# Gated cross-attention followed by a routed mixture-of-experts FFN with shared experts

A Trainium2 kernel in raw Bass, and a series of changes to it. Each change is traced through the code, then its result is given.

The kernel is written as one program per engine. `phase1` pipelines 32 batches over steps -3 to 32: at step s it loads and projects batch s+3 (`bl`), makes V for s+2 (`bv`), row maxima for s+1 (`bm`), exponentials and products for s (`be`), and the output for s-1 (`bf`). Each step has 16 slots that the tensor, vector and scalar engines each walk in their own program order, and hooks passed to `phase1` run ahead of a given step. PSUM banks such as `D0`, `D1` and `D2` serve several uses within a step, and buffers of a batch rotate by three. Counting semaphores order all engines and DMAs. `phase2` then runs the FFN over seven token groups, with hi and lo float32r halves of weights and activations.

## The inputs

The reference program's inputs, by name, type and shape:

~~~text
x: float32 [32, 100, 256]
ctx_1024: float32 [32, 361, 256]
g_xattn: float32 [1]
g_ffn: float32 [1]
L0_xattn_Wq: float32 [256, 256]
L0_xattn_bq: float32 [256]
L0_xattn_Wk: float32 [256, 256]
L0_xattn_bk: float32 [256]
L0_xattn_Wv: float32 [256, 256]
L0_xattn_bv: float32 [256]
L0_xattn_Wo: float32 [256, 256]
L0_xattn_bo: float32 [256]
L0_ffn_gate_weight: float32 [8, 256]
L0_ffn_gate_bias: float32 [8]
L0_ffn_up_weights: float32 [8, 128, 256]
L0_ffn_down_weights: float32 [8, 256, 128]
L0_ffn_shared_up_weight: float32 [512, 256]
L0_ffn_shared_down_weight: float32 [256, 512]
~~~

## The kernel

This version passes the check below. Parts that the changes do not touch are left out, as marked.

~~~python
from contextlib import ExitStack
import concourse.bass as bass
from concourse import mybir
F32 = mybir.dt.float32
BF16 = mybir.dt.bfloat16
F32R = mybir.dt.float32r
ALU = mybir.AluOpType
ACT = mybir.ActivationFunctionType
AX_X = mybir.AxisListType.X
B, SQ, SK, E = 32, 100, 361, 256
H, D = 16, 16
CI = E // 128
TOK = B * SQ
NE, HID, SHARED = 8, 128, 512
NJ = NE + SHARED // HID
EPS = 1e-5
SCALE = float(D) ** -0.5
ROUTED_SCALE = 2.5
K_PARTS = (0, 1, 2, 0, 1, 0)
Q_PARTS = (0, 0, 0, 1, 1, 2)
ROWS = 6 * D
MROWS = ROWS + 2
KT = 121
KSTEP = 120
NT = 3
HPU = 4
UNITS = H // HPU * NT
DV = 2 * D
GT = 4
TILES = TOK // 128
GROUPS = -(-TILES // GT)
SETS = NE + 1
LN_STATS, LN_NORM, LN_T = 3, 4, 5
K_AT, X_AT, Q_AT, SUM_AT, DIV_AT, ATT_AT, OUT_AT, KR_AT = (0, 3), 5, 7, 2, 3, 6, 8, 5
ROUTER_OPS = 19
def unit(u):
    return u // NT, u % NT
def upto(per, b, extra=0):
    n = per * b + extra
    return min(n, per * B) if isinstance(n, int) else n
def wait(eng, sem, value):
    if not (isinstance(value, int) and value <= 0):
        eng.wait_ge(sem, value)
class At:
    def __init__(self, k, c):
        self.k, self.c = k, c
        self.buf = c % 3
        self.round = k + c // 3
        self.n = k * 3 + c
    def __add__(self, d):
        return At(self.k, self.c + d)
def build(nc, x, ctx_t, g_x, g_f, wq, bq, wk, bk, wv, bv, wo, bo, gate_t, gate_b, up_t, down_t, sup_t, sdown_t, out):
    kscr = nc.dram_tensor("kscr", [B, 3, E, SK], BF16, kind="Internal").ap()
    qscr = nc.dram_tensor("qscr", [B, 3, E, SQ], BF16, kind="Internal").ap()
    x2scr = nc.dram_tensor("x2scr", [TOK, E], F32, kind="Internal").ap()
    with ExitStack() as ctx:
        def sb(name, shape, dt=F32):
            return ctx.enter_context(nc.sbuf_tensor(name, shape, dt))
        def sem(name):
            return ctx.enter_context(nc.semaphore(name))
        psum = ctx.enter_context(nc.psum_tensor("psum", [128, 8, 512], F32))
# ... lines 62 to 107 left out
        with ExitStack() as early:
            def sb1(name, shape, dt=F32):
                return early.enter_context(nc.sbuf_tensor(name, shape, dt))
# ... lines 111 to 120 left out
        big = sb("big", [128, 2, GT, NE, NE])
        weights_in = sem("weights_in")
        consts = sem("consts")
        ffn_weights_in = sem("ffn_weights_in")
        made = sem("made")
        fills = sem("fills")
        gates_ready = sem("gates_ready")
        gbo_ready = sem("gbo_ready")
# ... lines 129 to 162 left out
        N_WEIGHTS, N_CONST, N_FFN = 6 * 16, 8 * 16, 4 * 16
        ROW_BANK, SCORE_BANK, PV_BANK, D0, D1, D2 = (0, 1), (2, 3), 4, 5, 6, 7
        LN_BANK, LOGIT_BANK, UP_BANK, DOWN_BANK = 0, 1, (2, 3), (4, 6)
        def phase1(eng, do, before={}):
            def edge(s):
                before.get(s, lambda: None)()
                do(*(At((s + d) // 3, (s + d) % 3) if 0 <= s + d < B else None for d in (3, 2, 1, 0, -1)))
            loops = (B - 4) // 3 + 1
            for s in range(-3, 3):
                edge(s)
            with eng.Fori(1, loops - 1) as k:
                for c in range(3):
                    do(*(At(k, c + d) for d in (3, 2, 1, 0, -1)))
            for s in range(3 * (loops - 1), B + 1):
                edge(s)
        def first_of(g):
            return (0, 2)[g] if isinstance(g, int) and g < 2 else g * GT - 3
        def tiles_of(g):
            return g + 2 if isinstance(g, int) and g < 2 else GT
        def phase2(eng, ffn):
            ffn((0, 0, 0), (1, 1, 0))
            ffn((1, 1, 0), (2, 0, 1))
            with eng.Fori(0, 2) as k:
                ffn((k * 2 + 2, 0, k + 1), (k * 2 + 3, 1, k + 1))
                ffn((k * 2 + 3, 1, k + 1), (k * 2 + 4, 0, k + 2))
            ffn((6, 0, 3), None)
        FIRST_SLOTS = {3: 0, 7: 1}
        def slots_left(g):
            return range(len(FIRST_SLOTS) if isinstance(g, int) and g == 0 else 0, NJ)
        block = ctx.enter_context(nc.Block())
        @block.sync
        def _(sp):
            def load_consts():
                sp.dma_start(wv_s[:], wv.rearrange("(c p) n -> p c n", p=128)).then_inc(consts, 16)
                for n, g in enumerate((g_x, g_f)):
                    sp.dma_start(g_raw[:, n:n + 1], g.partition_broadcast(128)).then_inc(consts, 16)
                for dst, src in (
                    (wo_s, wo.rearrange("(c p) n -> p c n", p=128)),
                    (bv_s, bv.partition_broadcast(SQ)), (bo_s, bo.partition_broadcast(SQ)),
                    (gb_s, gate_b.partition_broadcast(128)),
                    (gate_s, gate_t.rearrange("(c p) n -> p c n", p=128)),
                ):
                    sp.dma_start(dst[:], src).then_inc(consts, 16)
            def load_ffn_weights():
                for dst, src, n in (
                    (up_s[:, :, 0:SHARED], sup_t, 128), (up_s[:, :, SHARED:], up_t, 128),
                    (down_s[:, 0:SHARED // HID, :], sdown_t, HID), (down_s[:, SHARED // HID:, :], down_t, HID),
                ):
                    sp.dma_start(dst, src.rearrange("(c p) n -> p c n", p=n)).then_inc(ffn_weights_in, 16)
            def load_ahead(b):
                wait(sp, v_mm, NT * (b.n - 2))
                sp.dma_start(ctxt[:, b.buf], ctx_t[b.n].rearrange("(c p) n -> p c n", p=128)).then_inc(ctx_in[b.buf], 16)
                wait(sp, xn_ready, b.n - 2)
                sp.dma_start(xl[:, b.buf], x[bass.ds(b.n * SQ, SQ), :]).then_inc(xl_in[b.buf], 16)
            def step(bl, bv, bm, be, bf):
                if bl is not None and not (isinstance(bl.n, int) and bl.n + 1 >= B):
                    load_ahead(bl + 1)
# ... lines 220 to 232 left out
                if bl is not None:
# ... lines 234 to 236 left out
                    sp.dma_start(qscr[bl.n].rearrange("r (a p) q -> p r a q", p=128), qp[:, bl.buf]).then_inc(qscr_out[bl.buf], 16)
                if bf is not None:
                    sp.wait_ge(x2_ready, bf.n + 1)
                    sp.dma_start(x2scr[bass.ds(bf.n * SQ, SQ), :], x2[:, bf.buf]).then_inc(x2_out[bf.buf], 16)
                if bm is not None:
                    sp.wait_ge(mrow_ready, bm.n + 1)
# ... lines 243 to 246 left out
            def group_of(v, whole, g):
                if isinstance(g, int) and g < 2:
                    return whole[first_of(g) * 128:(first_of(g) + tiles_of(g)) * 128, :].rearrange("(t p) e -> p t e", p=128)
                return v[g - 2]
            def load_group(g, p, k):
                sp.dma_start(xin2[:, p, 0:tiles_of(g)], group_of(x2_v, x2scr, g)).then_inc(ln_in[p], 16)
            def load_first():
                for i in range(3):
                    sp.wait_ge(x2_out[i], 16 * len(range(i, -(-tiles_of(0) * 128 // SQ), 3)))
                load_group(0, 0, 0)
            def ffn(now, ahead):
                g, p, k = now
                if ahead:
                    load_group(*ahead)
                sp.wait_ge(acc_ready, (g + 1) * SETS)
                sp.dma_start(group_of(out_v, out, g), y[:, p, 0:tiles_of(g)]).then_inc(y_out[p], 16)
            load_ahead(At(0, 0))
            for dst, src in ((wk_s, wk), (wq_s, wq)):
                sp.dma_start(dst[:], src.rearrange("(c p) n -> p c n", p=128)).then_inc(weights_in, 16)
            for half in range(2):
                for dst, src in ((bk_s, bk), (bq_s, bq)):
                    sp.dma_start(dst[:, half:half + 1], src.rearrange("(a p o) -> a p o", p=128, o=1)[half]).then_inc(weights_in, 16)
            load_consts()
            phase1(sp, step, {1: load_ffn_weights, B - 3: load_first})
            for i in range(3):
                sp.wait_ge(x2_out[i], 16 * len(range(i, B, 3)))
            phase2(sp, ffn)
            for p in range(2):
                sp.wait_ge(y_out[p], 16 * len(range(p, GROUPS, 2)))
        @block.gpsimd
        def _(gp):
            nc.gpsimd.memset(ident[:], 0.0).then_inc(made, 1)
            nc.gpsimd.memset(lower[:], 1.0).then_inc(made, 1)
            gp.wait_ge(made, 2)
            nc.gpsimd.affine_select(out=ident[:], in_=ident[:], compare_op=ALU.not_equal, fill=1.0, base=0,
                                    pattern=[[-1, 128]], channel_multiplier=1).then_inc(made, 1)
            nc.gpsimd.affine_select(out=lower[:], in_=lower[:], compare_op=ALU.is_gt, fill=0.0, base=0,
                                    pattern=[[1, NE], [-1, NE]], channel_multiplier=0).then_inc(made, 1)
            def make_rstd(mv, ve, rs, rows, n, inp, mid, outp, count):
                gp.wait_ge(inp, count)
                nc.gpsimd.tensor_tensor(ve, mv, eps_s[0:rows, 0:n], ALU.add).then_inc(mid, 1)
                gp.wait_ge(mid, count)
                nc.gpsimd.tensor_tensor(rs, ve, half_neg[0:rows, 0:n], ALU.pow).then_inc(outp, 1)
            gp.wait_ge(fills, 1)
            gp.wait_ge(made, 4)
            nc.gpsimd.memset(ks[0][ROWS:MROWS], 1.0).then_inc(made, 1)
            gp.wait_ge(made, 5)
            def step(bl, bv, bm, be, bf):
                if bl is not None:
                    b = bl.buf
                    make_rstd(meanvar[:, b, 1:2], vareps[:, b:b + 1], rstd[:, b:b + 1], SQ, 1,
                              meanvar_ready, vareps_ready, rstd_ready, bl.n + 1)
                if bf is not None:
                    gp.wait_ge(att0_ready, bf.n + 1)
                    wait(gp, att_t_mm, bf.n)
                    nc.gpsimd.tensor_tensor(att[:], att0[:], bv_s[:], ALU.add).then_inc(att_ready, 1)
                if bl is not None:
# ... lines 304 to 313 left out
                if be is not None:
# ... lines 315 to 317 left out
                    nc.gpsimd.tensor_tensor(xb[:, be.buf], xr[:, be.buf], gbo[:], ALU.add).then_inc(xb_ready, 1)
            def ln(g, p, k, part):
                n = tiles_of(g)
                if part == "norm":
                    make_rstd(meanvar2[:, p, 0:n, 1], vareps2[:, p, 0:n], rstd2[:, p, 0:n], 128, n,
                              t_meanvar, t_vareps, t_rstd, g + 1)
                elif part in range(n):
                    at = slice(part * 128, (part + 1) * 128)
                    gp.wait_ge(t_xhi, first_of(g) + part + 1)
                    nc.gpsimd.tensor_tensor(xlo[:, p, :, at], xraw[:, :, at], xhi[:, p, :, at],
                                            ALU.subtract).then_inc(t_xlo, 1)
            def square_lo(g, p, k, j):
                n = tiles_of(g) * 128
                gp.wait_ge(hi_ready, g * NJ + j + 1)
                nc.gpsimd.tensor_tensor(sq_lo[:, j % 3, 0:n], sq[:, j % 2, 0:n], sq_hi[:, j % 3, 0:n],
                                        ALU.subtract).then_inc(lo_ready, 1)
            def ffn(now, ahead):
                for j in range(NJ):
# ... lines 336 to 339 left out
                    if ahead and j == LN_STATS:
                        ln(*ahead, "norm")
                    if ahead and 0 <= j - LN_T < GT:
                        ln(*ahead, j - LN_T)
            phase1(gp, step, {0: lambda: gp.wait_ge(gbo_ready, 1),
                              B - 2: lambda: ln(0, 0, 0, "norm"),
                              B - 1: lambda: [ln(0, 0, 0, t) for t in range(tiles_of(0))]})
            for j in range(2):
                square_lo(0, 0, 0, j)
            phase2(gp, ffn)
        @block.scalar
        def _(act):
            act.wait_ge(weights_in, N_WEIGHTS)
            def make_gates():
                act.wait_ge(consts, N_CONST)
                nc.scalar.activation(g_tanh[:], g_raw[:], ACT.Tanh).then_inc(gates_ready, 1)
            def exp_unit(be, i):
                act.wait_ge(score_mm, UNITS * be.n + i + 1)
                wait(act, pv_mm, UNITS * (be.n - 1) + i + 1)
                nc.scalar.activation(probs[0:KT, i], psum[0:KT, SCORE_BANK[i % 2], 0:HPU * SQ], ACT.Exp,
                                     scale=SCALE).then_inc(exp_ready, 1)
# ... lines 361 to 363 left out
                if done is not None:
                    ins.then_inc(done, 1)
            def step(bl, bv, bm, be, bf):
                for i in range(H):
                    if not (bl or bv or bm or be) and i in FIRST_SLOTS:
                        slot((0, 0, 0), (1, 1, 0), FIRST_SLOTS[i])
                    if be is not None and 2 <= i < 2 + UNITS:
                        exp_unit(be, i - 2)
                    if bl is not None and i in K_AT:
                        half = K_AT.index(i)
                        act.wait_ge(k_mm, 2 * bl.n + half + 1)
                        wait(act, kp_ready, bl.n)
                        wait(act, kscr_out[bl.buf], bl.round * 16)
                        split_first(kf[:, half], kp[:, bl.buf, 0, half], psum[:, (D0, D1)[half], 0:SK],
                                    bk_s[:, half:half + 1], k_ready)
                    if bl is not None and i == X_AT:
                        act.wait_ge(xnt_mm, bl.n + 1)
                        wait(act, q_mm, bl.n)
                        nc.scalar.activation(xnt[:], psum[:, D2, 0:CI * SQ].rearrange("p (c q) -> p c q", c=CI),
                                             ACT.Copy).then_inc(xnt_ready, 1)
                    if bf is not None and i == ATT_AT:
                        act.wait_ge(att_t_mm, bf.n + 1)
                        wait(act, o_mm, bf.n)
                        nc.scalar.activation(att_t[:], psum[:, D0, 0:CI * SQ].rearrange("p (c q) -> p c q", c=CI),
                                             ACT.Copy).then_inc(att_t_ready, 1)
                    if bl is not None and i == Q_AT:
                        act.wait_ge(q_mm, bl.n + 1)
                        wait(act, qp_ready, bl.n)
                        wait(act, qscr_out[bl.buf], bl.round * 16)
                        for half in range(2):
                            split_first(qf[:, half], qp[:, bl.buf, 0, half], psum[:, D2, half * SQ:(half + 1) * SQ],
                                        bq_s[:, half:half + 1], q_ready if half else None)
                if be is not None:
                    act.wait_ge(pv_mm, UNITS * (be.n + 1))
                    wait(act, pvt_mm, be.n)
                    nc.scalar.activation(pvt[:], psum[:, PV_BANK, 0:HPU * SQ], ACT.Copy).then_inc(pvt_ready, 1)
                if bv is not None:
                    for t in range(NT):
                        act.wait_ge(v_mm, NT * bv.n + t + 1)
                        wait(act, pv_mm, UNITS * (bv.n - 2))
                        nc.scalar.activation(vs[0:KT, bv.buf, t, :, 0:D],
                                             psum[0:KT, (D2, D1, D2)[t], 0:E].rearrange("p (h d) -> p h d", h=H),
                                             ACT.Copy).then_inc(v_ready, 1)
            def split_up():
                for i in range(3):
                    act.wait_ge(kscr_out[i], 16 * len(range(i, B, 3)))
                act.wait_ge(kp_ready, B)
                act.wait_ge(ffn_weights_in, N_FFN)
                nc.scalar.activation(up_hi[:], up_s[:], ACT.Copy).then_inc(weights_hi, 1)
            def split_down():
                act.wait_ge(v_mm, NT * B)
                act.wait_ge(kp_ready, B)
                nc.scalar.activation(down_hi[:], down_s[:], ACT.Copy).then_inc(weights_hi, 1)
            def ln(g, p, k, part):
                n = tiles_of(g)
                if part in range(n):
                    at = slice(part * 128, (part + 1) * 128)
                    bank = psum[:, LN_BANK, 0:CI * 128].rearrange("p (c q) -> p c q", c=CI)
                    act.wait_ge(t_xnt_mm, first_of(g) + part + 1)
                    wait(act, logit_mm, g)
                    wait(act, t_xlo, first_of(g))
                    nc.scalar.activation(xraw[:, :, at], bank, ACT.Copy)
                    wait(act, up_mm, NJ * (g - 1))
                    nc.scalar.activation(xhi[:, p, :, at], bank, ACT.Copy).then_inc(t_xhi, 1)
                if part != "route":
                    return
                act.wait_ge(logit_mm, g + 1)
                wait(act, cw_ready, g)
                nc.scalar.activation(rt[:, 0, 0:n], psum[:, LOGIT_BANK, 0:n * NE].rearrange("p (t e) -> p t e", e=NE),
                                     ACT.Exp, scale=-1.0).then_inc(esig_ready, 1)
# ... lines 434 to 442 left out
            def slot(now, ahead, j):
                if j + 2 < NJ:
                    square_hi(*now, j + 2)
                elif ahead:
                    square_hi(*ahead, j + 2 - NJ)
                if ahead and 0 <= j - LN_T < GT:
                    ln(*ahead, j - LN_T)
                if ahead and j == LN_T + GT:
                    ln(*ahead, "route")
            def ffn(now, ahead):
                for j in slots_left(now[0]):
                    slot(now, ahead, j)
            phase1(act, step, {-1: make_gates, B - 2: lambda: (split_up(), split_down()),
                               B - 1: lambda: [ln(0, 0, 0, t) for t in range(tiles_of(0))],
                               B: lambda: (ln(0, 0, 0, "route"), square_hi(0, 0, 0, 0), square_hi(0, 0, 0, 1))})
            phase2(act, ffn)
        @block.vector
        def _(dve):
            nc.vector.memset(half_neg[:], -0.5)
            nc.vector.memset(eps_s[:], EPS)
            nc.vector.memset(zero[:], 0.0).then_inc(fills, 1)
            def fill_k(i):
                nc.vector.memset(ks[i][ROWS:MROWS], 1.0).then_inc(fills, 1)
            def fill_v_and_bias():
                nc.vector.memset(vs[:, :, :, :, D:DV], 1.0).then_inc(fills, 1)
                dve.wait_ge(consts, N_CONST)
                dve.wait_ge(gates_ready, 1)
                nc.vector.tensor_scalar(gbo[:], bo_s[:], g_tanh[0:SQ, 0:1], None, ALU.mult).then_inc(gbo_ready, 1)
# ... lines 471 to 475 left out
                return ins
            def step(bl, bv, bm, be, bf):
                for h in range(H):
                    if bm is not None:
                        dve.wait_ge(row_mm, H * bm.n + h + 1)
                        if h == 0:
                            wait(dve, mt_mm, bm.n)
                        nc.vector.tensor_reduce(negmax[:, h:h + 1], psum[0:SQ, ROW_BANK[h % 2], 0:SK],
                                                axis=AX_X, op=ALU.max, negate=True).then_inc(max_ready, 1)
                    if bl is not None and h == 0:
                        b = bl.buf
                        dve.wait_ge(xl_in[b], (bl.round + 1) * 16)
                        nc.vector.bn_stats(stats[:, b], xl[:, b]).then_inc(stats_done, 1)
                        aggregate(stats[:, b, 0:1], [(meanvar[:, b], stats[:, b])], SQ, stats_done,
                                  bl.n + 1).then_inc(meanvar_ready, 1)
                    if bl is not None and h == 2:
                        dve.wait_ge(rstd_ready, bl.n + 1)
                        wait(dve, xnt_mm, bl.n)
                        nc.vector.tensor_scalar(xn[:], xl[:, b], meanvar[:, b, 0:1], rstd[:, b:b + 1],
                                                ALU.subtract, ALU.mult).then_inc(xn_ready, 1)
                    if bf is not None and h == DIV_AT:
                        pv = psum[0:SQ, D2, :].rearrange("p (h r) -> p h r", r=DV)
                        dve.wait_ge(pvt_mm, bf.n + 1)
                        nc.vector.reciprocal(rden[:], pv[:, :, D]).then_inc(rden_ready, 1)
                        dve.wait_ge(rden_ready, bf.n + 1)
                        wait(dve, att_ready, bf.n)
                        nc.vector.tensor_tensor(att0[:].rearrange("p (h d) -> p h d", h=H), pv[:, :, 0:D],
                                                rden[:].unsqueeze(2).broadcast_to([SQ, H, D]), ALU.mult).then_inc(att0_ready, 1)
                    if bl is not None and h == KR_AT:
                        dve.wait_ge(k_ready, 2 * bl.n + 2)
                        wait(dve, kp_ready, bl.n)
                        nc.vector.tensor_tensor(kr[:], kf[:], kp[:, b, 0], ALU.subtract).then_inc(kr_ready, 1)
                    if bf is not None and h == OUT_AT + 1:
                        dve.wait_ge(o_mm, bf.n + 1)
                        dve.wait_ge(xb_ready, bf.n + 1)
                        nc.vector.scalar_tensor_tensor(out=x2[:, bf.buf], in0=psum[0:SQ, D1, 0:E], scalar=g_tanh[0:SQ, 0:1],
                                                       in1=xb[:, bf.buf], op0=ALU.mult, op1=ALU.add).then_inc(x2_ready, 1)
                if bm is not None:
                    dve.wait_ge(mt_mm, bm.n + 1)
                    prev = bm + -1
                    wait(dve, m_in[prev.buf], (prev.round + 1) * 32)
                    nc.vector.tensor_copy(mrow[:, 0], psum[0:H, D0, 0:SQ]).then_inc(mhi_ready, 1)
                    dve.wait_ge(mhi_ready, bm.n + 1)
                    nc.vector.tensor_tensor(mrow[:, 1], psum[0:H, D0, 0:SQ], mrow[:, 0], ALU.subtract).then_inc(mrow_ready, 1)
            def route(g, p):
                n = tiles_of(g)
                done = [g * ROUTER_OPS]
                def link(ins):
                    done[0] = done[0] + 1
                    ins.then_inc(router, 1)
                    dve.wait_ge(router, done[0])
                esig, den, score, sfc = (rt[:, i, 0:n] for i in (0, 1, 2, 3))
                hi, lo, m1, m2 = (rt[:, i, 0:n, 0:4] for i in (4, 5, 6, 7))
                keep, masked, rank, w = (rt[:, i, 0:n] for i in (8, 9, 10, 11))
                halves = lambda v: v.rearrange("p t (g e) -> p t g e", g=2)
                dve.wait_ge(esig_ready, g + 1)
                link(nc.vector.tensor_scalar(den, esig, 1.0, None, ALU.add))
# ... lines 533 to 536 left out
                link(nc.vector.tensor_tensor(lo, pair[:, :, :, 0], pair[:, :, :, 1], ALU.min))
                two = lambda v: v.rearrange("p t (g r) -> p t g r", r=2)
                link(nc.vector.tensor_tensor(m1[:, :, 0:2], two(hi)[:, :, :, 0], two(hi)[:, :, :, 1], ALU.max))
                link(nc.vector.tensor_tensor(m1[:, :, 2:4], two(hi)[:, :, :, 0], two(hi)[:, :, :, 1], ALU.min))
# ... lines 541 to 561 left out
                return w, den
            def ln(g, p, k, part):
                n = tiles_of(g)
                if part == "norm":
                    dve.wait_ge(ln_in[p], k * 16 + 16)
                    for t in range(n):
                        nc.vector.bn_stats(stats2[:, p, t], xin2[:, p, t]).then_inc(t_stats, 1)
                    aggregate(stats2[:, p, n - 1, 0:1], [(meanvar2[:, p, t], stats2[:, p, t]) for t in range(n)], 128,
                              t_stats, first_of(g) + n).then_inc(t_meanvar, 1)
                if part == "normalise":
                    dve.wait_ge(t_rstd, g + 1)
                    wait(dve, t_xnt_mm, first_of(g))
                    for t in range(n):
                        nc.vector.tensor_scalar(xn2[:, t], xin2[:, p, t], meanvar2[:, p, t, 0:1], rstd2[:, p, t:t + 1],
                                                ALU.subtract, ALU.mult).then_inc(t_xn, 1)
                if part != "route":
                    return
                w, den = route(g, p)
                nc.vector.tensor_scalar(rt[:, 4, 0:n, 0:1], den[:, :, 0:1], 1e-20, None, ALU.add).then_inc(norm_chain, 1)
                dve.wait_ge(norm_chain, 3 * g + 1)
                nc.vector.reciprocal(rt[:, 5, 0:n, 0:1], rt[:, 4, 0:n, 0:1]).then_inc(norm_chain, 1)
                dve.wait_ge(norm_chain, 3 * g + 2)
                nc.vector.tensor_scalar(rt[:, 6, 0:n, 0:1], rt[:, 5, 0:n, 0:1], g_tanh[:, 1:2], None,
                                        ALU.mult).then_inc(norm_chain, 1)
                dve.wait_ge(norm_chain, 3 * g + 3)
                wait(dve, acc_ready, SETS * (g - 1))
                nc.vector.scalar_tensor_tensor(out=cw[:, p, 0:n], in0=w, scalar=ROUTED_SCALE,
                                               in1=rt[:, 6, 0:n, 0:1].broadcast_to([128, n, NE]),
                                               op0=ALU.mult, op1=ALU.mult).then_inc(cw_ready, 1)
            def weights_lo():
                dve.wait_ge(weights_hi, 2)
                dve.wait_ge(score_mm, UNITS * (B - 1))
                nc.vector.tensor_tensor(up_lo[:], up_s[:], up_hi[:], ALU.subtract).then_inc(lo_weights, 1)
                nc.vector.tensor_tensor(down_lo[:], down_s[:], down_hi[:], ALU.subtract).then_inc(lo_weights, 1)
            def accumulate(g, p, k, i):
                n = tiles_of(g)
                dve.wait_ge(down_mm, g * NJ + SHARED // HID + i)
                if i == 0:
                    wait(dve, y_out[p], k * 16)
                else:
                    wait(dve, acc_ready, g * SETS + i)
                bank = DOWN_BANK[(p + i) % 2]
                if i == 0:
                    for t in range(0, n, 2):
                        m = min(2, n - t)
                        ins = nc.vector.scalar_tensor_tensor(
                            out=y[:, p, t:t + m].rearrange("p t e -> p (t e)"), in0=psum[:, bank + t // 2, 0:m * E],
                            scalar=g_tanh[:, 1:2], in1=xin2[:, p, t:t + m].rearrange("p t e -> p (t e)"),
                            op0=ALU.mult, op1=ALU.add)
                else:
                    if i == 1:
                        dve.wait_ge(cw_ready, g + 1)
                    for t in range(n):
                        ins = nc.vector.scalar_tensor_tensor(
                            out=y[:, p, t], in0=psum[:, bank + t // 2, (t % 2) * E:(t % 2 + 1) * E],
                            scalar=cw[:, p, t, i - 1:i], in1=y[:, p, t], op0=ALU.mult, op1=ALU.add)
                ins.then_inc(acc_ready, 1)
            def ffn(now, ahead):
                for j in range(NJ):
                    if j == 0:
                        ln(*now, "route")
                    if j >= SHARED // HID:
                        accumulate(*now, j - SHARED // HID)
                    if ahead and j == LN_STATS:
                        ln(*ahead, "norm")
                    if ahead and j == LN_NORM:
                        ln(*ahead, "normalise")
                accumulate(*now, SETS - 1)
            fill_k(1)
            phase1(dve, step, {-1: lambda: fill_k(2), 0: fill_v_and_bias, B - 2: lambda: (ln(0, 0, 0, "norm"), ln(0, 0, 0, "normalise")), B - 1: weights_lo})
            phase2(dve, ffn)
        @block.tensor
        def _(pe):
            mm = nc.tensor.matmul
            pe.wait_ge(weights_in, N_WEIGHTS)
            pe.wait_ge(made, 4)
            def row_scores(b, h):
                wait(pe, max_ready, H * b.n + h - 1)
                if h == 0:
                    pe.wait_ge(qs_in[b.buf], (b.round + 1) * (6 * 16))
                    pe.wait_ge(ks_in[b.buf], (b.round + 1) * (3 * 16))
                mm(psum[0:SQ, ROW_BANK[h % 2], 0:SK], qs[0:ROWS, b.buf, h], ks[b.buf][0:ROWS, h],
                   start=True, stop=True).then_inc(row_mm, 1)
            def static(*values):
                return all(isinstance(v, int) for v in values)
            def k_proj(b, half):
                if half == 0:
                    pe.wait_ge(ctx_in[b.buf], (b.round + 1) * 16)
                    wait(pe, mrow_ready, upto(1, b.n - 2))
                    if static(b.n) and b.n <= 2:
                        wait(pe, k_ready, 2 * b.n - 1)
                else:
                    wait(pe, v_ready, upto(NT, b.n - 2, 2))
                    if static(b.n) and b.n <= 1:
                        wait(pe, k_ready, 2 * b.n)
                for c in range(CI):
                    ins = mm(psum[:, (D0, D1)[half], 0:SK], wk_s[:, c, half * 128:(half + 1) * 128], ctxt[:, b.buf, c],
                             start=(c == 0), stop=(c == CI - 1))
                ins.then_inc(k_mm, 1)
            def x_transpose(b):
                pe.wait_ge(xn_ready, b.n + 1)
                wait(pe, att0_ready, b.n - 3)
                if static(b.n) and b.n <= 3:
                    wait(pe, v_ready, NT * (b.n - 1))
                    wait(pe, q_ready, b.n)
                for c in range(CI):
                    ins = nc.tensor.transpose(psum[:, D2, c * SQ:(c + 1) * SQ], xn[:, c * 128:(c + 1) * 128], ident[0:SQ, 0:SQ])
                ins.then_inc(xnt_mm, 1)
            def q_proj(b):
                pe.wait_ge(xnt_ready, b.n + 1)
                for half in range(2):
                    for c in range(CI):
                        ins = mm(psum[:, D2, half * SQ:(half + 1) * SQ], wq_s[:, c, half * 128:(half + 1) * 128],
                                 xnt[:, c], start=(c == 0), stop=(c == CI - 1))
                ins.then_inc(q_mm, 1)
# ... lines 677 to 691 left out
            def scores(b, u):
                wait(pe, exp_ready, UNITS * b.n + u - 1)
                if u == 0:
                    pe.wait_ge(m_in[b.buf], (b.round + 1) * 32)
                c, t = unit(u)
                for j in range(HPU):
                    h = c * HPU + j
                    ins = mm(psum[0:KT, SCORE_BANK[u % 2], j * SQ:(j + 1) * SQ], ks[b.buf][0:MROWS, h, t * KSTEP:t * KSTEP + KT],
                             qs[0:MROWS, b.buf, h], start=True, stop=True)
                ins.then_inc(score_mm, 1)
            def times_v(b, u):
                pe.wait_ge(exp_ready, UNITS * b.n + u + 1)
                if u == 0:
                    pe.wait_ge(v_ready, NT * (b.n + 1))
                    wait(pe, pvt_ready, b.n)
                c, t = unit(u)
                n = KT if t == NT - 1 else KSTEP
                for j in range(HPU):
                    ins = mm(psum[j * DV:(j + 1) * DV, PV_BANK, c * SQ:(c + 1) * SQ], vs[0:n, b.buf, t, c * HPU + j],
                             probs[0:n, u, j * SQ:(j + 1) * SQ], start=(t == 0), stop=(t == NT - 1))
                ins.then_inc(pv_mm, 1)
            def pv_transpose(b):
                pe.wait_ge(pvt_ready, b.n + 1)
                wait(pe, v_ready, upto(NT, b.n + 3))
                if static(b.n) and b.n + 2 >= B:
                    pe.wait_ge(att0_ready, b.n)
                for c in range(H // HPU):
                    ins = nc.tensor.transpose(psum[0:SQ, D2, c * 128:(c + 1) * 128], pvt[:, c * SQ:(c + 1) * SQ], ident[:])
                ins.then_inc(pvt_mm, 1)
            def att_transpose(b):
                pe.wait_ge(att_ready, b.n + 1)
                wait(pe, k_ready, upto(2, b.n + 4, 1))
                if static(b.n) and b.n + 4 >= B:
                    pe.wait_ge(mrow_ready, upto(1, b.n + 2))
                for c in range(CI):
                    ins = nc.tensor.transpose(psum[:, D0, c * SQ:(c + 1) * SQ], att[:, c * 128:(c + 1) * 128], ident[0:SQ, 0:SQ])
                ins.then_inc(att_t_mm, 1)
            def out_proj(b):
                pe.wait_ge(att_t_ready, b.n + 1)
                wait(pe, k_ready, upto(2, b.n + 4, 2))
                if static(b.n) and b.n + 4 >= B:
                    pe.wait_ge(v_ready, upto(NT, b.n + 2, 2))
                for c in range(CI):
                    ins = mm(psum[0:SQ, D1, 0:E], att_t[:, c], wo_s[:, c], start=(c == 0), stop=(c == CI - 1))
                ins.then_inc(o_mm, 1)
            def max_transpose(b):
                pe.wait_ge(max_ready, H * (b.n + 1))
                wait(pe, att_t_ready, b.n - 1)
                if static(b.n) and (b.n <= 1 or b.n + 2 >= B):
                    pe.wait_ge(k_ready, upto(2, b.n + 2, 1))
                nc.tensor.transpose(psum[0:H, D0, 0:SQ], negmax[:], ident[0:SQ, 0:SQ]).then_inc(mt_mm, 1)
            def step(bl, bv, bm, be, bf):
                for i in range(H):
                    if not (bl or bv or bm or be) and i in FIRST_SLOTS:
                        slot((0, 0, 0), (1, 1, 0), FIRST_SLOTS[i])
                    if bm is not None:
                        row_scores(bm, i)
                    if bf is not None and i == SUM_AT:
                        pv_transpose(bf)
                    if be is not None and 2 <= i < 2 + UNITS:
                        scores(be, i - 2)
                    if bl is not None and i in K_AT:
                        k_proj(bl, K_AT.index(i))
                    if bl is not None and i == X_AT:
                        x_transpose(bl)
                    if bf is not None and i == ATT_AT:
                        att_transpose(bf)
                    if bl is not None and i == Q_AT:
                        q_proj(bl)
                    if bf is not None and i == OUT_AT:
                        out_proj(bf)
                    if be is not None and 4 <= i < 4 + UNITS:
                        times_v(be, i - 4)
                if bv is not None:
                    v_proj(bv, 0)
                if bm is not None:
                    max_transpose(bm)
                if bv is not None:
                    v_proj(bv, 1)
                    v_proj(bv, 2)
            def ln(g, p, k, part):
                n = tiles_of(g)
                if part in range(n):
                    t = part
                    pe.wait_ge(t_xn, first_of(g) + t + 1)
                    wait(pe, t_xhi, first_of(g) + t)
                    for c in range(CI):
                        ins = nc.tensor.transpose(psum[:, LN_BANK, c * 128:(c + 1) * 128],
                                                  xn2[:, t, c * 128:(c + 1) * 128], ident[:])
                    ins.then_inc(t_xnt_mm, 1)
                if part != "route":
                    return
                pe.wait_ge(t_xhi, first_of(g) + n)
                wait(pe, esig_ready, g)
                for t in range(n):
                    for c in range(CI):
                        ins = mm(psum[:, LOGIT_BANK, t * NE:(t + 1) * NE], xraw[:, c, t * 128:(t + 1) * 128], gate_s[:, c],
                                 start=(c == 0), stop=(c == CI - 1))
                ins.then_inc(logit_mm, 1)
            def up(g, p, k, j):
                if j == 0:
                    pe.wait_ge(t_xlo, first_of(g) + tiles_of(g))
                wait(pe, relu_ready, g * NJ + j - 1)
                n = tiles_of(g) * 128
                at = slice(j * HID, (j + 1) * HID)
                parts = [(w[:, c, at], v[:, p, c, 0:n]) for c in range(CI)
                         for w, v in ((up_hi, xhi), (up_hi, xlo), (up_lo, xhi))]
                for i, (w, v) in enumerate(parts):
                    ins = mm(psum[:, UP_BANK[j % 2], 0:n], w, v, start=(i == 0), stop=(i == len(parts) - 1))
                ins.then_inc(up_mm, 1)
# ... lines 802 to 815 left out
            def slot(now, ahead, j):
                if j + 2 < NJ:
                    up(*now, j + 2)
                elif ahead:
                    up(*ahead, j + 2 - NJ)
                down(*now, j)
                if ahead and 0 <= j - LN_T < GT:
                    ln(*ahead, j - LN_T)
                if ahead and j == LN_T + GT:
                    ln(*ahead, "route")
            def ffn(now, ahead):
                if isinstance(now[0], int) and now[0] == 0:
                    pe.wait_ge(x2_ready, B)
                    pe.wait_ge(att0_ready, B)
                    pe.wait_ge(mrow_ready, B)
                for j in slots_left(now[0]):
                    slot(now, ahead, j)
            def transposes_first():
                pe.wait_ge(max_ready, H * B)
                for t in range(tiles_of(0)):
                    ln(0, 0, 0, t)
            def ups_first():
                ln(0, 0, 0, "route")
                pe.wait_ge(exp_ready, UNITS * B)
                pe.wait_ge(lo_weights, 2)
                for j in range(2):
                    up(0, 0, 0, j)
            phase1(pe, step, {-2: lambda: pe.wait_ge(consts, N_CONST), 0: lambda: (pe.wait_ge(fills, 4), pe.wait_ge(made, 5)), B - 1: transposes_first, B: ups_first})
            phase2(pe, ffn)
_ORDER = ("x", "ctx_t", "g_x", "g_f", "wq", "bq", "wk", "bk", "wv", "bv", "wo", "bo",
          "gate_t", "gate_b", "up_t", "down_t", "sup_t", "sdown_t")
def kernel(**inputs):
    import numpy as np
    import concourse.bacc as bacc
    from concourse.bass_utils import run_bass_kernel_spmd as run
    i = {k: np.asarray(v) for k, v in inputs.items()}
    def by_dim(w):
        return w.reshape(w.shape[:-1] + (H, D)).swapaxes(-1, -2).reshape(w.shape)
    laid = {
        "x": i["x"].reshape(TOK, E),
        "ctx_t": i["ctx_1024"].transpose(0, 2, 1),
        "g_x": i["g_xattn"], "g_f": i["g_ffn"],
        "wq": by_dim(i["L0_xattn_Wq"]), "bq": by_dim(i["L0_xattn_bq"]),
        "wk": by_dim(i["L0_xattn_Wk"]), "bk": by_dim(i["L0_xattn_bk"]),
        "wv": i["L0_xattn_Wv"], "bv": i["L0_xattn_bv"], "wo": i["L0_xattn_Wo"], "bo": i["L0_xattn_bo"],
        "gate_t": i["L0_ffn_gate_weight"].T, "gate_b": i["L0_ffn_gate_bias"],
        "up_t": i["L0_ffn_up_weights"].reshape(NE * HID, E).T,
        "down_t": i["L0_ffn_down_weights"].transpose(0, 2, 1).reshape(NE * HID, E),
# ... lines 864 to 867 left out
    for name in _ORDER:
        a = np.ascontiguousarray(laid[name])
        arrays[f"in_{name}"] = a
        args.append(nc.dram_tensor(f"in_{name}", a.shape, mybir.dt.from_np(a.dtype), kind="ExternalInput").ap())
    args.append(nc.dram_tensor("out_0", (TOK, E), F32, kind="ExternalOutput").ap())
# ... lines 873 to 876 left out
~~~

## The check

Each version is built for the chip and then run in the instruction-level simulator with its race detector on. The run must end, and the outputs must be finite and agree with the reference within bounds. A version can fail by a data race (a PSUM bank conflict among them), a semaphore race, a deadlock, NaN or inf, wrong values, a read of memory that it has not written, or a refusal by the build. The simulator fills memory that was never written with NaN and refuses most reads of bytes that still belong to an earlier tile.

## Change 1, to the kernel above

~~~diff
--- before.py
+++ after.py
@@ -381,12 +381,12 @@
                         wait(act, q_mm, bl.n)
                         nc.scalar.activation(xnt[:], psum[:, D2, 0:CI * SQ].rearrange("p (c q) -> p c q", c=CI),
                                              ACT.Copy).then_inc(xnt_ready, 1)
-                    if bf is not None and i == ATT_AT:
+                    if bf is not None and i == 6:
                         act.wait_ge(att_t_mm, bf.n + 1)
                         wait(act, o_mm, bf.n)
                         nc.scalar.activation(att_t[:], psum[:, D0, 0:CI * SQ].rearrange("p (c q) -> p c q", c=CI),
                                              ACT.Copy).then_inc(att_t_ready, 1)
-                    if bl is not None and i == Q_AT:
+                    if bl is not None and i == 7:
                         act.wait_ge(q_mm, bl.n + 1)
                         wait(act, qp_ready, bl.n)
                         wait(act, qscr_out[bl.buf], bl.round * 16)
@@ -408,7 +408,6 @@
                 for i in range(3):
                     act.wait_ge(kscr_out[i], 16 * len(range(i, B, 3)))
                 act.wait_ge(kp_ready, B)
-                act.wait_ge(ffn_weights_in, N_FFN)
                 nc.scalar.activation(up_hi[:], up_s[:], ACT.Copy).then_inc(weights_hi, 1)
             def split_down():
                 act.wait_ge(v_mm, NT * B)
~~~

In the scalar engine's `step`, the change writes the literals 6 and 7 for `ATT_AT` and `Q_AT`, and it removes `act.wait_ge(ffn_weights_in, N_FFN)` from `split_up`. Two things are to be checked: whether the DMAs into `up_s` and `down_s` are ordered before the activations that read them, and whether `weights_lo`, which waits on `weights_hi`, reads `up_s` and `down_s` only after they have landed.

`ATT_AT` is 6 and `Q_AT` is 7, so the literals move nothing. SP calls `load_ffn_weights` ahead of step 1 and issues four DMAs into `up_s` and `down_s`. Behind them on the same queue it issues the DMA from `qp[:, bl.buf]` for batches 4 to 31, with 128 partitions on both sides and therefore on all 16 engines.

At step 28 the scalar engine handles batch 31, buffer 1, round 10. `wait(act, qscr_out[bl.buf], bl.round * 16)` then needs 160, which is all ten DMAs of batches 1, 4, ..., 28. The Trainium skill, "DMA: Bandwidth & Descriptors", states that an engine's semaphore increment lands only after every earlier write from that engine. The weights are therefore in SBUF. `split_up` and `split_down` stand at step `B - 2`, which is 30, later in scalar program order.

Each of their activations adds 1 to `weights_hi`. `weights_lo` waits for 2, so its subtractions follow both activations and, through them, the wait of step 28.

Verdict: it passes the check.

Result: the version passed the check.

## Change 2, to the kernel above

~~~diff
--- before.py
+++ after.py
@@ -31,7 +31,7 @@
 GROUPS = -(-TILES // GT)
 SETS = NE + 1
 LN_STATS, LN_NORM, LN_T = 3, 4, 5
-K_AT, X_AT, Q_AT, SUM_AT, DIV_AT, ATT_AT, OUT_AT, KR_AT = (0, 3), 5, 7, 2, 3, 6, 8, 5
+K_AT, X_AT, Q_AT, SUM_AT, DIV_AT, ATT_AT, OUT_AT, KR_AT = (0, 3), 5, 7, 2, 3, 5, 8, 5
 ROUTER_OPS = 19
 def unit(u):
     return u // NT, u % NT
@@ -266,8 +266,7 @@
             for half in range(2):
                 for dst, src in ((bk_s, bk), (bq_s, bq)):
                     sp.dma_start(dst[:, half:half + 1], src.rearrange("(a p o) -> a p o", p=128, o=1)[half]).then_inc(weights_in, 16)
-            load_consts()
-            phase1(sp, step, {1: load_ffn_weights, B - 3: load_first})
+            phase1(sp, step, {-2: load_consts, 1: load_ffn_weights, B - 3: load_first})
             for i in range(3):
                 sp.wait_ge(x2_out[i], 16 * len(range(i, B, 3)))
             phase2(sp, ffn)
@@ -627,8 +626,7 @@
                     if ahead and j == LN_NORM:
                         ln(*ahead, "normalise")
                 accumulate(*now, SETS - 1)
-            fill_k(1)
-            phase1(dve, step, {-1: lambda: fill_k(2), 0: fill_v_and_bias, B - 2: lambda: (ln(0, 0, 0, "norm"), ln(0, 0, 0, "normalise")), B - 1: weights_lo})
+            phase1(dve, step, {-2: lambda: fill_k(1), 0: fill_v_and_bias, B - 2: lambda: (ln(0, 0, 0, "norm"), ln(0, 0, 0, "normalise")), B - 1: weights_lo})
             phase2(dve, ffn)
         @block.tensor
         def _(pe):
~~~

The change sets `ATT_AT` to 5, calls `load_consts` at step -2 of `phase1`, moves `fill_k(1)` to step -2 on the vector engine and removes the call of `fill_k(2)`. Two things are to be checked: whether `att_transpose` writes bank `D0` only after its earlier contents have been read, and whether the increments of `fills` reach the count in `pe.wait_ge(fills, 4)`.

In one step `k_proj(bl, 0)` writes `D0` at slot 0 and `att_transpose(bf)` now writes it at slot 5. With bl = bf + 4, `wait(pe, k_ready, upto(2, b.n + 4, 1))` asks for 2·bl + 1, which is the scalar engine's read of that half. `max_transpose`, the next writer, waits for `att_t_ready` at bf + 1. Semaphores order the bank at slot 5 as they did at slot 6.

`fills` gains 1 from the memset of `zero`, 1 from `fill_k(1)` at step -2 and 1 from `fill_v_and_bias` at step 0, so 3. The tensor engine's hook at step 0 has `pe.wait_ge(fills, 4)` and stops there. It has issued 16 row scores, for batch 0; the vector engine enters step 0 and needs `row_mm` at 17. It has issued six `k_proj` halves; the scalar engine needs `k_mm` at 7 for batch 3. Both producers stand behind the stopped wait, and the vector engine's three increments are spent.

`ks[2][ROWS:MROWS]` also loses its memset, but `scores` first reads it at step 2, beyond the stop.

Verdict: it deadlocks.

Result: the version deadlocked.

~~~text
DeadlockException: Deadlock detected!
simulate(): machine quiescent with 8 timeline(s) still parked — deadlock:
  The program has branches, so an instruction said to be still to come may never run.
  Core 0: PE is stuck at I-4357 (EventSemaphore, just before kernel.py:641): fills (Sem104) is 3 and must be >= 4. Everything found on this core that adds to it has run; DVE I-2750 (Memset, kernel.py:466) is the last in program order.
  Core 0: ACT is stuck at I-1184 (EventSemaphore, just before kernel.py:361): k_mm (Sem145) is 6 and must be >= 7. PE I-4363 (Matmult, kernel.py:656) would add 1, but comes 5 instructions after I-4357, where PE is stuck; 15 more instructions would add to it.
[cut]
~~~

## Change 3, to the kernel above

~~~diff
--- before.py
+++ after.py
@@ -31,7 +31,7 @@
 GROUPS = -(-TILES // GT)
 SETS = NE + 1
 LN_STATS, LN_NORM, LN_T = 3, 4, 5
-K_AT, X_AT, Q_AT, SUM_AT, DIV_AT, ATT_AT, OUT_AT, KR_AT = (0, 3), 5, 7, 2, 3, 6, 8, 5
+K_AT, X_AT, Q_AT, SUM_AT, DIV_AT, ATT_AT, OUT_AT, KR_AT = (0, 3), 5, 7, 2, 3, 5, 8, 5
 ROUTER_OPS = 19
 def unit(u):
     return u // NT, u % NT
@@ -266,8 +266,7 @@
             for half in range(2):
                 for dst, src in ((bk_s, bk), (bq_s, bq)):
                     sp.dma_start(dst[:, half:half + 1], src.rearrange("(a p o) -> a p o", p=128, o=1)[half]).then_inc(weights_in, 16)
-            load_consts()
-            phase1(sp, step, {1: load_ffn_weights, B - 3: load_first})
+            phase1(sp, step, {-2: load_consts, 1: load_ffn_weights, B - 3: load_first})
             for i in range(3):
                 sp.wait_ge(x2_out[i], 16 * len(range(i, B, 3)))
             phase2(sp, ffn)
@@ -627,8 +626,7 @@
                     if ahead and j == LN_NORM:
                         ln(*ahead, "normalise")
                 accumulate(*now, SETS - 1)
-            fill_k(1)
-            phase1(dve, step, {-1: lambda: fill_k(2), 0: fill_v_and_bias, B - 2: lambda: (ln(0, 0, 0, "norm"), ln(0, 0, 0, "normalise")), B - 1: weights_lo})
+            phase1(dve, step, {-2: lambda: fill_k(1), -1: lambda: fill_k(2), 0: fill_v_and_bias, B - 2: lambda: (ln(0, 0, 0, "norm"), ln(0, 0, 0, "normalise")), B - 1: weights_lo})
             phase2(dve, ffn)
         @block.tensor
         def _(pe):
~~~

The change sets `ATT_AT` to 5, calls `load_consts` at step -2 of `phase1`, and moves `fill_k(1)` into `phase1` at step -2, with `fill_k(2)` left at step -1. Two things are to be checked: whether every engine can finish step -3 before the `consts` DMAs are issued, and whether `att_transpose` writes bank `D0` only after its earlier contents have been read.

At step -3 only `bl` exists, as batch 0; `bv`, `bm`, `be` and `bf` are `None`. Its printed work needs `weights_in`, `made`, `fills` at 1, and the `ctxt` and `xl` loads that SP issues before `phase1`. The waits on `consts` stand later: the tensor engine's hook at -2, `make_gates` at -1 and `fill_v_and_bias` at 0. Batch 0's projections therefore reach SP without them. SP then comes to its own hook at -2, where eight DMAs add 128, equal to `N_CONST`. `fills` receives 1 each from `zero`, `fill_k(1)`, `fill_k(2)` and the `vs` memset, all issued before the vector engine's step 0, which meets the awaited 4.

`att_transpose` at slot 5 waits for `k_ready` at 2·bl + 1, so the first K half has left `D0`. That `k_proj` had itself waited for `mrow_ready`, the reads of the previous step's `max_transpose`. The input of `att_transpose` comes through `att_ready` from the division at vector slot 3, fed by `pv_transpose` at slot 2. The scalar copy at slot 5 adds `att_t_ready`, which `max_transpose` awaits before writing `D0` again.

Verdict: it passes the check.

Result: the version passed the check.

## Change 4, to the kernel above

~~~diff
--- before.py
+++ after.py
@@ -493,7 +493,7 @@
                         wait(dve, xnt_mm, bl.n)
                         nc.vector.tensor_scalar(xn[:], xl[:, b], meanvar[:, b, 0:1], rstd[:, b:b + 1],
                                                 ALU.subtract, ALU.mult).then_inc(xn_ready, 1)
-                    if bf is not None and h == DIV_AT:
+                    if bf is not None and h == 3:
                         pv = psum[0:SQ, D2, :].rearrange("p (h r) -> p h r", r=DV)
                         dve.wait_ge(pvt_mm, bf.n + 1)
                         nc.vector.reciprocal(rden[:], pv[:, :, D]).then_inc(rden_ready, 1)
@@ -501,11 +501,11 @@
                         wait(dve, att_ready, bf.n)
                         nc.vector.tensor_tensor(att0[:].rearrange("p (h d) -> p h d", h=H), pv[:, :, 0:D],
                                                 rden[:].unsqueeze(2).broadcast_to([SQ, H, D]), ALU.mult).then_inc(att0_ready, 1)
-                    if bl is not None and h == KR_AT:
+                    if bl is not None and h == 4:
                         dve.wait_ge(k_ready, 2 * bl.n + 2)
                         wait(dve, kp_ready, bl.n)
                         nc.vector.tensor_tensor(kr[:], kf[:], kp[:, b, 0], ALU.subtract).then_inc(kr_ready, 1)
-                    if bf is not None and h == OUT_AT + 1:
+                    if bf is not None and h == 10:
                         dve.wait_ge(o_mm, bf.n + 1)
                         dve.wait_ge(xb_ready, bf.n + 1)
                         nc.vector.scalar_tensor_tensor(out=x2[:, bf.buf], in0=psum[0:SQ, D1, 0:E], scalar=g_tanh[0:SQ, 0:1],
~~~

In the vector engine's `step`, the change writes literals for the slot names: the division stays at 3, the `kr` subtraction moves from 5 to 4, and the `x2` operation moves from 9 to 10. Two things are to be checked: whether the wait on `k_ready` at slot 4 can be met without a cycle through `max_ready`, and whether `x2` reads bank `D1` before `v_proj` overwrites it.

At slot 4 the vector engine issues that slot's maximum and then waits for `k_ready` at `2 * bl.n + 2`. The scalar engine supplies it in slot 3, after `k_proj(bl, 1)` in the tensor engine's slot 3. That slot begins with `row_scores(bm, 3)`, which waits for `max_ready` at 16·bm + 2, the maxima of slots 0 and 1. The scalar engine's `exp_unit(be, 1)` needs `scores(be, 1)`, which stands ahead of that `k_proj`. Every link is older than vector slot 4, so the wait closes no circle.

`x2` reads `D1` after `o_mm`, from `out_proj` at slot 8. `v_proj(bv, 1)` stands behind `max_transpose(bm)`, which waits for `max_ready` at 16·(bm + 1). The sixteenth maximum is issued at vector slot 15, behind slot 10 on a strict FIFO queue. `bf` and `bv` coexist only in steps 1 to 29, where `bm` exists. In steps 30 and 31 the next `out_proj` waits through `att_t_ready` and `att_ready` for the following step's division, which also follows slot 10. After step 32 the tensor engine's `ffn` has `pe.wait_ge(x2_ready, B)`.

Verdict: it passes the check.

Result: the version passed the check.

## Change 5, on top of change 1

~~~diff
--- before.py
+++ after.py
@@ -381,12 +381,12 @@
                         wait(act, q_mm, bl.n)
                         nc.scalar.activation(xnt[:], psum[:, D2, 0:CI * SQ].rearrange("p (c q) -> p c q", c=CI),
                                              ACT.Copy).then_inc(xnt_ready, 1)
-                    if bf is not None and i == 6:
+                    if bf is not None and i == ATT_AT:
                         act.wait_ge(att_t_mm, bf.n + 1)
                         wait(act, o_mm, bf.n)
                         nc.scalar.activation(att_t[:], psum[:, D0, 0:CI * SQ].rearrange("p (c q) -> p c q", c=CI),
                                              ACT.Copy).then_inc(att_t_ready, 1)
-                    if bl is not None and i == 7:
+                    if bl is not None and i == Q_AT:
                         act.wait_ge(q_mm, bl.n + 1)
                         wait(act, qp_ready, bl.n)
                         wait(act, qscr_out[bl.buf], bl.round * 16)
@@ -408,6 +408,7 @@
                 for i in range(3):
                     act.wait_ge(kscr_out[i], 16 * len(range(i, B, 3)))
                 act.wait_ge(kp_ready, B)
+                act.wait_ge(ffn_weights_in, N_FFN)
                 nc.scalar.activation(up_hi[:], up_s[:], ACT.Copy).then_inc(weights_hi, 1)
             def split_down():
                 act.wait_ge(v_mm, NT * B)
@@ -745,19 +746,19 @@
                         slot((0, 0, 0), (1, 1, 0), FIRST_SLOTS[i])
                     if bm is not None:
                         row_scores(bm, i)
-                    if bf is not None and i == SUM_AT:
+                    if bl is not None and i < 2:
+                        k_proj(bl, i)
+                    if bf is not None and i == 2:
                         pv_transpose(bf)
                     if be is not None and 2 <= i < 2 + UNITS:
                         scores(be, i - 2)
-                    if bl is not None and i in K_AT:
-                        k_proj(bl, K_AT.index(i))
-                    if bl is not None and i == X_AT:
+                    if bl is not None and i == 4:
                         x_transpose(bl)
-                    if bf is not None and i == ATT_AT:
+                    if bf is not None and i == 6:
                         att_transpose(bf)
-                    if bl is not None and i == Q_AT:
+                    if bl is not None and i == 7:
                         q_proj(bl)
-                    if bf is not None and i == OUT_AT:
+                    if bf is not None and i == 9:
                         out_proj(bf)
                     if be is not None and 4 <= i < 4 + UNITS:
                         times_v(be, i - 4)
@@ -839,7 +840,7 @@
                 pe.wait_ge(lo_weights, 2)
                 for j in range(2):
                     up(0, 0, 0, j)
-            phase1(pe, step, {-2: lambda: pe.wait_ge(consts, N_CONST), 0: lambda: (pe.wait_ge(fills, 4), pe.wait_ge(made, 5)), B - 1: transposes_first, B: ups_first})
+            phase1(pe, step, {B - 1: transposes_first, B: ups_first})
             phase2(pe, ffn)
 _ORDER = ("x", "ctx_t", "g_x", "g_f", "wq", "bq", "wk", "bk", "wv", "bv", "wo", "bo",
           "gate_t", "gate_b", "up_t", "down_t", "sup_t", "sdown_t")
~~~

The change restores the scalar engine's slot names and its `ffn_weights_in` wait, moves the tensor engine's `k_proj`, `x_transpose` and `out_proj` to other slots, and removes its `phase1` waits on `consts`, `fills` and `made`. Two things are to be checked: whether `wv_s` has landed before `v_proj` reads it, and whether the memsets of `ks` and `vs` are ordered before `scores` and `times_v`.

SP calls `load_consts()` before `phase1`. In step -3 it issues `load_ahead(bl + 1)` on the same queue, filling `ctxt[:, 1]` over 128 partitions and so on all 16 engines. The Trainium skill, "DMA: Bandwidth & Descriptors", has each engine's increment land after that engine's earlier writes. `k_proj` for batch 1 waits for `ctx_in[1]` at 16 in slot 0 of step -2, and the first `v_proj` stands at that step's end, so `wv_s` has landed, and with it `wo_s` and `gate_s`.

GpSimd waits for `made` at 5, past the `ks[0]` memset, before it gives `rstd_ready`. The vector engine needs that for `xn_ready`, which `x_transpose` awaits in step -3. The vector engine issues `fill_k(1)`, `fill_k(2)` and the `vs` memset ahead of step 0's maxima, on a strict FIFO queue. In step 0 `row_scores(bm, 2)` waits for `max_ready` at 17, the first of those maxima; `scores(be, 0)` follows it, and `times_v` starts at slot 4. The moved calls keep their own waits: `v_ready` guards `D1` for `k_proj`, and `att0_ready` guards `D2` for `x_transpose`. No circle closes: that `v_ready` comes from the previous step, `att0_ready` comes from vector slot 3, which needs tensor work up to slot 3, and the wait on `o_mm` in vector slot 9 needs tensor work up to slot 9, where `row_scores` asks for the maxima of slots 0 to 7.

Verdict: it passes the check.

Result: the version passed the check.

## Change 6, on top of change 3

~~~diff
--- before.py
+++ after.py
@@ -380,12 +380,12 @@
                         wait(act, q_mm, bl.n)
                         nc.scalar.activation(xnt[:], psum[:, D2, 0:CI * SQ].rearrange("p (c q) -> p c q", c=CI),
                                              ACT.Copy).then_inc(xnt_ready, 1)
-                    if bf is not None and i == ATT_AT:
+                    if bf is not None and i == 6:
                         act.wait_ge(att_t_mm, bf.n + 1)
                         wait(act, o_mm, bf.n)
                         nc.scalar.activation(att_t[:], psum[:, D0, 0:CI * SQ].rearrange("p (c q) -> p c q", c=CI),
                                              ACT.Copy).then_inc(att_t_ready, 1)
-                    if bl is not None and i == Q_AT:
+                    if bl is not None and i == 7:
                         act.wait_ge(q_mm, bl.n + 1)
                         wait(act, qp_ready, bl.n)
                         wait(act, qscr_out[bl.buf], bl.round * 16)
@@ -407,7 +407,6 @@
                 for i in range(3):
                     act.wait_ge(kscr_out[i], 16 * len(range(i, B, 3)))
                 act.wait_ge(kp_ready, B)
-                act.wait_ge(ffn_weights_in, N_FFN)
                 nc.scalar.activation(up_hi[:], up_s[:], ACT.Copy).then_inc(weights_hi, 1)
             def split_down():
                 act.wait_ge(v_mm, NT * B)
~~~

In the scalar engine's `step`, the change writes 6 for `ATT_AT`, which is 5 elsewhere, and 7 for `Q_AT`, and it removes the `ffn_weights_in` wait from `split_up`. Two things are to be checked: whether the copy into `att_t` at slot 6 keeps the engines' waits free of a cycle, and whether the DMAs into `up_s` and `down_s` are ordered before the activations that read them.

`ATT_AT` is 5, so the tensor engine issues `att_transpose` at slot 5, while the scalar copy waits for `att_t_mm` at slot 6. Its other wait, `o_mm` at bf, belongs to the previous step. Before the copy, `exp_unit(be, 4)` needs `scores(be, 4)` from tensor slot 6. That matmul waits for `exp_ready` at 12·be + 3, given by scalar slot 4. Up to `out_proj` at slot 8 the tensor engine asks of this step's scalar work at most for `exp_ready` at 12·be + 5, which `exp_unit(be, 4)` gives ahead of the copy, for `k_ready` from scalar slots 0 and 3, and for `xnt_ready` from scalar slot 5. `out_proj` then finds `att_t_ready`, so no circle closes.

SP issues the four weight DMAs ahead of step 1 and the `qp` DMAs of batches 4 and up behind them, each across 128 partitions and 16 engines. In step 28 the scalar engine needs `qscr_out[1]` at 160, the ten DMAs through batch 28. By the Trainium skill, "DMA: Bandwidth & Descriptors", those increments follow each engine's earlier writes. `split_up` and `split_down` come at step 30, so `up_s` and `down_s` are complete.

Verdict: it passes the check.

Result: the version passed the check.
